# A change to a kernel

A Trainium2 kernel in raw Bass. Each change is traced through the code before it is run; then its result is given, and at the end why.

## The inputs

The reference program's inputs, by name, type and shape:

~~~text
L0_attn_x: float32 [2, 1024, 256]
L0_attn_Wqk: float32 [256, 256]
L0_attn_bqk: float32 [256]
L0_attn_Wv: float32 [256, 256]
L0_attn_bv: float32 [256]
L0_attn_Wu: float32 [256, 256]
L0_attn_bu: float32 [256]
L0_attn_Wo: float32 [256, 256]
L0_attn_bo: float32 [256]
L0_attn_ln_g: float32 [256]
L0_attn_ln_b: float32 [256]
L0_ffn_gate_w: float32 [8, 256]
L0_ffn_w1: float32 [8, 512, 256]
L0_ffn_w2: float32 [8, 256, 512]
L0_ffn_w3: float32 [8, 512, 256]
~~~

## The kernel

This version passes the check below. Parts that the changes do not touch are left out, as marked.

~~~python
import math
from contextlib import ExitStack
import concourse.bass as bass
from concourse import mybir
F32 = mybir.dt.float32
F16 = mybir.dt.float16
I32 = mybir.dt.int32
ALU = mybir.AluOpType
ACT = mybir.ActivationFunctionType
AX = mybir.AxisListType
P = 128
D = 256
KD = D // P
TOKENS = 2048
BATCHES = 2
TT = TOKENS // P
TB = TT // BATCHES
NP = TT // 2
HD = 16
E = 8
I = 512
IC = I // P
TOPK = 2
ST = TOPK * TOKENS // P + E - 1
PADS = ST - TOPK * TOKENS // P
WCOLS = 2 * KD * I + IC * D
W1, W3, W2 = 0, KD * I, 2 * KD * I
ROW = D + 2
AC = E + 4 * D
GATE, WU, WQ, WO = 0, E, E + D, E + 3 * D
SCALE = 64.0
K_SCALE = SCALE
V_SCALE = 2.0 * SCALE
KV_SCALE = 1.0 / K_SCALE
# ... lines 35 to 41 stand in the diff
    with ctx:
        def sb(name, shape, dt=F32):
            return ctx.enter_context(nc.sbuf_tensor(name, shape, dt))
        def psum(name):
            return ctx.enter_context(nc.psum_tensor(name, [P, 512], F32))
        def sem(name):
            return ctx.enter_context(nc.semaphore(name))
        def view(base, start, shape, dt=F32):
            n = 1
            for s in shape:
                n *= s
            words = n if dt != F16 else n // 2
            v = base[:, start:start + words]
            if dt != F32:
                v = v.bitcast(dt)
            if len(shape) == 2:
                v = v.rearrange("p (a b) -> p a b", b=shape[1])
            if len(shape) == 3:
                v = v.rearrange("p (a b c) -> p a b c", b=shape[1], c=shape[2])
            return v
        regions = sb("regions", [P, (E + 2) * WCOLS])
        w16 = regions[:, 0:E * WCOLS].bitcast(F16).rearrange("p (e h c) -> p e h c", e=E, h=2)
        attn32 = view(regions, 9 * WCOLS, [KD * AC])
        wa16 = sb("wa16", [P, 2, KD * AC], F16)
        area = sb("area", [P, TT * D])
        xrow = sb("xrow", [P, TT, ROW])
        xT = sb("xT", [P, TT, 2 * KD, P], F16)
        uT = xT[:, :, :, :].rearrange("p t c i -> p (t c i)").bitcast(F32)
        kT = sb("kT", [P, TT, 2 * KD, P], F16)
        xn32 = kT[:, :, :, :].rearrange("p t c i -> p (t c i)").bitcast(F32).rearrange("p (t d) -> p t d", d=D)
# ... lines 72 to 83 left out
        before = sb("before", [P, E, E])
        step128 = sb("step128", [P, TT])
        tile_no = sb("tile_no", [P, ST])
        pad_no = sb("pad_no", [P, PADS])
        stats = sb("stats", [P, TT, 6])
        mv = sb("mv", [P, TT, 2])
        rstd = sb("rstd", [P, TT])
        m16 = sb("m16", [P, TT, E], F16)
        slot = sb("slot", [P, TOPK, TT], I32)
        gap_in = sb("gap_in", [P, TT])
        gate2 = sb("gate2", [P, TT])
        warm = sb("warm", [P, 1])
        padslot = sb("padslot", [P, PADS], I32)
        tile_expert = sb("tile_expert", [P, ST], I32)
# ... lines 98 to 101 left out
        shift = sb("shift", [P, TT])
        kv32 = [view(area, 512 * r, [2 * D]) for r in range(CH)]
        krow = view(area, 2048, [CH, 2 * D], F16)
        n32 = view(area, 512, [2, D])
        n16 = view(area, 1024, [2, 2 * D], F16)
        yT = view(area, 1536, [KD, 2 * P])
        z32 = view(area, 2048, [KD * 2 * P])
        z16 = view(area, 2560, [2, KD * 2 * P], F16)
        fin = view(area, 3072, [2, D])
        stats2 = view(area, 3584, [2, 6])
        mv2 = view(area, 3600, [2, 2])
        rstd2 = view(area, 3608, [2])
        stage = regions[:, E * WCOLS:(E + 2) * WCOLS]
        xg = [view(stage, 256 * r, [2 * KD, P], F16) for r in range(4)]
        meta = [view(stage, 1024 + 4 * r, [2]) for r in range(4)]
        s32 = [view(stage, 1040 + 512 * r, [I]) for r in range(2)]
        h32 = [view(stage, 2064 + 512 * r, [I]) for r in range(2)]
        h16 = [view(stage, 3088 + 512 * r, [2, I], F16) for r in range(2)]
        ysb = [view(stage, 4112 + 256 * r, [D]) for r in range(2)]
        hT = [view(stage, 4624 + 512 * r, [2 * IC, P], F16) for r in range(2)]
        bank = [psum(f"bank{i}") for i in range(8)]
        ps_gate, ps_route = bank[0], bank[1]
        ps_qv, ps_kv = bank[2:4] + bank[6:8], bank[4:6]
        ps_x, ps_u = ps_qv, bank[0:2]
        ps_a, ps_b = bank[0:2], bank[2:4]
        ps_y = bank[4:6]
# ... lines 128 to 134 stand in the diff
        pool_const = sem("pool_const")
        consts_ready = sem("consts_ready")
        log_scale_set = sem("log_scale_set")
        qv_bias_loaded = sem("qv_bias_loaded")
        bias_hi = sem("bias_hi")
        bias_scaled = sem("bias_scaled")
        bias_lo = sem("bias_lo")
        warm_done = sem("warm_done")
        attn_hi = sem("attn_hi")
        attn_lo = sem("attn_lo")
# ... lines 145 to 150 stand in the diff
        mv_done = sem("mv_done")
        rstd_done = sem("rstd_done")
# ... lines 153 to 158 stand in the diff
        scores_done = sem("scores_done")
        route_step = sem("route_step")
        gap_ready = sem("gap_ready")
        gexp_ready = sem("gexp_ready")
        mask_ready = sem("mask_ready")
        ranks_done = sem("ranks_done")
        gate_ready = sem("gate_ready")
        slot_ready = sem("slot_ready")
        scattered1 = [sem(f"scattered1_{g}") for g in range(TT // CH)]
        pads_scattered = sem("pads_scattered")
        gate2_placed = sem("gate2_placed")
# ... lines 170 to 172 left out
        exps_ready = sem("exps_ready")
        kv32_ready = sem("kv32_ready")
# ... lines 175 to 216 left out
            eng.wait_ge(semaphore, value)
            eng.sem_inc(held, 1)
        x_tiles = x.rearrange("(t p) d -> p t d", p=P)
        out_pairs = out[0:TOKENS, :].rearrange("(i j p) d -> p i j d", j=2, p=P)
        slot_tiles = slots.rearrange("(s p) c -> p s c", p=P)
        slots16 = slots.bitcast(F16).rearrange("(s p) c -> s p c", p=P)
        xrow16 = xrow[:, :, 0:D].bitcast(F16)
        def loops(make):
            make(0, 0)
            return [(1, NP // BATCHES, 0), (NP // BATCHES, NP, 1)]
        block = ctx.enter_context(nc.Block())
# ... lines 228 to 235 stand in the diff
            def load_expert(e):
                sp.dma_start(regions[:, (e + 2) * WCOLS:(e + 3) * WCOLS], wexp[e]).then_inc(raw_loaded[e], 16)
            for e in range(E - 1):
                load_expert(e)
            sp.wait_ge(attn_lo, 1 + KD)
            load_expert(E - 1)
            def transpose_k(g):
                sp.wait_ge(kl_ready, CH * (g + 1))
                sp.dma_start_transpose(kT[:, CH * g:CH * (g + 1), :, :].rearrange("p t c i -> p (t c) i"),
                                       krow[:, :, :].rearrange("p t d -> p (t d)")).then_inc(kT_done, 16)
            transpose_k(0)
            sp.dma_start(out[0:TOKENS, :], x).then_inc(base_written, 16)
            sp.wait_ge(consts_ready, 1)
            sp.dma_start(out[TOKENS:TOKENS + P, :], padrow[:, 0:D]).then_inc(base_written, 16)
            transpose_k(1)
            transpose_k(2)
            for g in range(TT // CH):
                sp.wait_ge(scattered1[g], 16 * CH)
            sp.wait_ge(pads_scattered, 16 * PADS)
            sp.wait_ge(scattered2, 16 * TT)
            sp.wait_ge(w_lo, E - 2)
            def load_x(t, r, first=False):
                if not first:
                    hold(sp, b_done, t - 3)
                sp.dma_start_transpose(
                    xg[r], slots16[bass.ds(t, 1), :, 0:2 * D].rearrange("a p c -> (a p) c")
                ).then_inc(xg_loaded[r], 16)
            def slot_step(t, r, first=False, more=True):
                r2 = r % 2
                hold(sp, hl_ready, t + 1)
                if not (first and r < 2):
                    hold(sp, y_done, t - 1)
                sp.dma_start_transpose(hT[r2], h16[r2][:, :, :].rearrange("p h i -> p (h i)")
                                       ).then_inc(hT_done[r2], 16)
                if more:
                    load_x(t + 3, (r + 3) % 4, first and r == 0)
                if not first:
                    hold(sp, y_added, 16 * (t - 3))
                sp.dma_start(meta[r], slot_tiles[:, bass.ds(t, 1), D:ROW].rearrange("p a c -> p (a c)")
# ... lines 275 to 281 left out
            with sp.Fori(1, NP) as i:
                for r in range(4):
                    slot_step(4 * i + r, r)
            for t in range(4 * NP, ST):
                slot_step(t, t % 4, more=t + 3 < ST)
            sp.wait_ge(y_added, 16 * ST)
            sp.wait_ge(fin_added, 16 * NP)
        @block.gpsimd
        def _(pool):
# ... lines 291 to 294 left out
            g.memset(before[:], 1.0).then_inc(pool_const, 1)
            g.memset(padrow[:], 0.0).then_inc(pool_const, 1)
            g.memset(ones[:], 1.0).then_inc(pool_const, 1)
            g.iota(rev[:], pattern=[[-1, E]], base=E, channel_multiplier=0,
                   allow_small_or_imprecise_dtypes=True).then_inc(pool_const, 1)
            g.iota(step128[:], pattern=[[P, TT]], base=0, channel_multiplier=0,
                   allow_small_or_imprecise_dtypes=True).then_inc(pool_const, 1)
            g.iota(tile_no[:], pattern=[[1, ST]], base=0, channel_multiplier=0,
                   allow_small_or_imprecise_dtypes=True).then_inc(pool_const, 1)
            g.iota(pad_no[:], pattern=[[P, PADS]], base=0, channel_multiplier=1,
                   allow_small_or_imprecise_dtypes=True).then_inc(pool_const, 1)
            g.iota(xrow[:, :, D:D + 1].bitcast(I32), pattern=[[P, TT], [0, 1]], base=0,
                   channel_multiplier=1).then_inc(pool_const, 1)
            g.iota(row_no[:], pattern=[[0, 1]], base=0, channel_multiplier=1,
                   allow_small_or_imprecise_dtypes=True).then_inc(pool_const, 1)
            pool.wait_ge(pool_const, 12)
            g.affine_select(out=ident[:], in_=ident[:], compare_op=ALU.not_equal, fill=1.0, base=0,
                            pattern=[[-1, P]], channel_multiplier=1).then_inc(pool_const, 1)
            g.affine_select(out=strict[:], in_=strict[:], compare_op=ALU.is_gt, fill=0.0, base=0,
                            pattern=[[1, P]], channel_multiplier=-1).then_inc(pool_const, 1)
            g.affine_select(out=before[:], in_=before[:], compare_op=ALU.is_gt, fill=0.0, base=0,
                            pattern=[[1, E], [-1, E]], channel_multiplier=0).then_inc(pool_const, 1)
            blocks = kv_mask[:, :].rearrange("p (g d) -> p g d", d=HD)
            g.affine_select(out=blocks, in_=blocks, compare_op=ALU.is_ge, fill=0.0, base=0,
                            pattern=[[-HD, P // HD], [0, HD]], channel_multiplier=1).then_inc(pool_const, 1)
            g.iota(padrow[:, D:D + 1].bitcast(I32), pattern=[[0, 1]], base=TOKENS,
                   channel_multiplier=1).then_inc(pool_const, 1)
            pool.wait_ge(pool_const, 17)
            g.affine_select(out=blocks, in_=blocks, compare_op=ALU.is_ge, fill=0.0, base=HD - 1,
                            pattern=[[HD, P // HD], [0, HD]], channel_multiplier=-1).then_inc(consts_ready, 1)
            pool.wait_ge(qv_bias_loaded, 16)
            g.tensor_scalar(qv_bias[:, 0:D], qv_bias[:, 0:D], SCALE, SCALE, ALU.mult, ALU.add
# ... lines 327 to 333 stand in the diff
            pool.wait_ge(bias_hi, 1)
# ... lines 335 to 349 stand in the diff
            pool.wait_ge(slot_ready, 2)
            for c in range(PADS):
                scatter(padslot[:, c:c + 1], padrow[:]).then_inc(pads_scattered, 16)
            for c in range(TT // CH):
                pool.wait_ge(scattered1[c], 16 * CH)
                g.tensor_copy(xrow[:, CH * c:CH * (c + 1), D + 1:D + 2],
                              gate2[:, CH * c:CH * (c + 1)].unsqueeze(2)).then_inc(gate2_placed, 1)
                pool.wait_ge(gate2_placed, c + 1)
                for t in range(CH * c, CH * (c + 1)):
                    scatter(slot[:, 1, t:t + 1], xrow[:, t, :]).then_inc(scattered2, 16)
            def add_expert(t, r, r2):
                hold(pool, y_ready, t + 1)
                g.indirect_dma_start(out, bass.IndirectOffsetOnAxis(ap=meta[r][:, 0:1].bitcast(I32), axis=0),
                                     ysb[r2], None, compute_op=ALU.add).then_inc(y_added, 16)
                pool.wait_ge(y_added, 16 * (t + 1))
            def add_attention(p):
                hold(pool, fin_ready, p + 1)
                g.dma_start(out_pairs[:, bass.ds(p, 1), :, :].rearrange("p a j d -> p (a j) d"), fin,
                            accum_op=ALU.add).then_inc(fin_added, 16)
# ... lines 369 to 377 left out
            for t in range(4 * NP, ST):
                add_expert(t, t % 4, t % 2)
        @block.scalar
        def _(act):
            a = nc.scalar
            act.wait_ge(log_scale_set, 1)
            a.activation(warm[:], log_scale[:], ACT.Exp).then_inc(warm_done, 1)
            act.wait_ge(bias_scaled, 2)
            a.activation(qv_bias16[:], qv_bias[:], ACT.Copy).then_inc(bias_hi, 1)
            def x_hi(t):
                act.wait_ge(xn_ready, t + 1)
                a.activation(xrow16[:, t, 0:D], xn32[:, t, :], ACT.Copy).then_inc(xh_ready, 1)
            def xT_out(t):
                act.wait_ge(x_turned, t + 1)
                a.activation(xT[:, t, :, :].rearrange("p c i -> p (c i)"), ps_x[t % CH][:],
                             ACT.Copy).then_inc(xT_act, 1)
            for t in range(CH):
                x_hi(t)
            for t in range(CH):
                xT_out(t)
            act.wait_ge(attn_loaded, 16)
            a.activation(wa16[:, 0, :], attn32, ACT.Copy, scale=SCALE).then_inc(attn_hi, 1)
# ... lines 400 to 410 stand in the diff
                act.wait_ge(raw_loaded[e], 16)
# ... lines 412 to 420 stand in the diff
            def exps(i, first=False, tiles=range(CH)):
                for r in tiles:
                    t = CH * i + r
                    act.wait_ge(qv_done, t + 1)
                    if not first:
                        act.wait_ge(kl_ready, t + 1 - CH)
                        act.wait_ge(kv_mm, t + 1 - CH)
                    a.activation(kv32[r][:, 0:D], ps_qv[r][:, 0:D], ACT.Exp, bias=log_scale[:, 0:1],
                                 scale=1.0 / SCALE).then_inc(exps_ready, 1)
                    a.activation(kv32[r][:, D:2 * D], ps_qv[r][:, D:2 * D], ACT.Tanh, scale=0.5 / SCALE
                                 ).then_inc(exps_ready, 1)
            def halves(i, first=False):
                if not first:
                    act.wait_ge(kT_done, 16 * i)
                for r in range(CH):
                    t = CH * i + r
                    act.wait_ge(kv32_ready, 2 * (t + 1))
                    a.activation(krow[:, r, 0:D], kv32[r][:, 0:D], ACT.Copy, bias=-SCALE
                                 ).then_inc(kh_ready, 1)
                    a.activation(kv32[r][:, 0:D], kv32[r][:, 0:D], ACT.Copy, bias=-SCALE
                                 ).then_inc(kh_ready, 1)
            def kv_halves(b):
                act.wait_ge(kvm_ready, 2 * (b + 1))
                a.activation(kv16[:, b, 0, :], kvm[:, :, :].rearrange("p c d -> p (c d)"), ACT.Copy
                             ).then_inc(kv_hi, 1)
            def u_out(p):
                act.wait_ge(u_done, p + 1)
                if p == 0:
                    act.wait_ge(bias_loaded, 32)
                for c in range(KD):
                    a.activation(uT[:, (p * KD + c) * 2 * P:(p * KD + c + 1) * 2 * P],
# ... lines 452 to 469 stand in the diff
            halves(2)
            kv_halves(0)
# ... lines 472 to 484 stand in the diff
                act.wait_ge(a_done, t + 1)
                wait(act, h_ready, t - 1)
                a.activation(s32[r2], ps_a[r2][:], ACT.Silu, scale=1.0 / SCALE).then_inc(s_ready, 1)
            def h_hi(t, r2, visit2):
                act.wait_ge(h_ready, t + 1)
                wait(act, hT_done[r2], 16 * visit2)
                a.activation(h16[r2][:, 0, :], h32[r2], ACT.Copy).then_inc(hh_ready, 1)
            def y_out(t, r, r2, visit):
                act.wait_ge(y_done, t + 1)
                act.wait_ge(meta_loaded[r], 16 * (visit + 1))
                wait(act, y_added, 16 * (t - 1))
                a.activation(ysb[r2], ps_y[r2][:, 0:D], ACT.Copy, scale=meta[r][:, 1:2]
                             ).then_inc(y_ready, 1)
            def u_gates(p):
                pair = uT[:, bass.ds(p * KD * 2 * P, KD * 2 * P)]
                if isinstance(p, int) and p == 0:
                    act.wait_ge(uT_ready, KD * NP)
                a.activation(pair, pair, ACT.Silu).then_inc(gates_ready, 1)
            def n_hi(p):
                act.wait_ge(n_ready, 2 * (p + 1))
                wait(act, nT_done, p)
                a.activation(n16[:, :, 0:D], n32, ACT.Copy).then_inc(nh_ready, 1)
            def y_norm(p):
                act.wait_ge(nT_done, p + 1)
                wait(act, z_ready, p)
                for c in range(KD):
                    a.activation(yT[:, c, :], ps_c0[:, c * 2 * P:(c + 1) * 2 * P], ACT.Identity,
                                 bias=par[:, 2, c:c + 1], scale=par[:, 1, c:c + 1]).then_inc(yT_ready, 1)
            def z_hi(p):
                act.wait_ge(z_ready, p + 1)
                wait(act, f_done, p)
                a.activation(z16[:, 0, :], z32, ACT.Copy).then_inc(zh_ready, 1)
# ... lines 517 to 541 left out
            for t in range(4 * NP, ST):
# ... lines 543 to 545 left out
            for t in range(ST - 2, ST):
                y_out(t, t % 4, t % 2, t // 4)
        @block.vector
        def _(dve):
            v = nc.vector
            v.memset(log_scale[:], math.log(SCALE) - 1.0).then_inc(log_scale_set, 1)
            def rsqrt(y, var, ve, sq, eps, done, call):
                n = [RSQRT_OPS * call]
                def link(instruction):
                    n[0] = n[0] + 1
                    instruction.then_inc(done, 1)
                    dve.wait_ge(done, n[0])
                link(v.tensor_scalar(ve, var, eps, None, ALU.add))
                link(v.tensor_scalar(y.bitcast(I32), ve.bitcast(I32), -0.5, float(0x5f3759df),
                                     ALU.mult, ALU.add))
                for _ in range(NEWTON):
                    link(v.tensor_tensor(sq, y, y, ALU.mult))
                    link(v.scalar_tensor_tensor(sq, sq, -0.5, ve, ALU.mult, ALU.mult))
# ... lines 564 to 569 stand in the diff
                    v.bn_aggr(mv[:, t, :], stats[:, t, :]).then_inc(mv_done, 1)
                dve.wait_ge(mv_done, t0 + n)
                rsqrt(rstd[:, t0:t0 + n], mv[:, t0:t0 + n, 1:2].rearrange("p t a -> p (t a)"),
                      newton[:, 0, t0:t0 + n], newton[:, 1, t0:t0 + n], EPS, rstd_done, call)
                v.scalar_tensor_tensor(shift[:, t0:t0 + n], mv[:, t0:t0 + n, 0:1].rearrange("p t a -> p (t a)"),
                                       -1.0, rstd[:, t0:t0 + n], ALU.mult, ALU.mult).then_inc(shift_ready, 1)
            def rows(t0, n):
                for t in range(t0, t0 + n):
                    v.tensor_scalar(xn32[:, t, :], area[:, t * D:(t + 1) * D], rstd[:, t:t + 1], shift[:, t:t + 1],
                                    ALU.mult, ALU.add).then_inc(xn_ready, 1)
            def attn_part(chunks, c0, c1):
                def cols(u):
# ... lines 582 to 609 stand in the diff
                    n *= s
# ... lines 611 to 627 stand in the diff
            padf = tmp([PADS, E])
            padn = tmp([PADS])
            def per_tile(u):
                return u.unsqueeze(2).broadcast_to([P, TT, E])
            def per_expert(u):
                return u.unsqueeze(1).broadcast_to([P, TT, E])
            dve.wait_ge(consts_ready, 1)
            dve.wait_ge(scores_done, TT)
            sc = ps_gate[:, 0:TT * E].rearrange("p (t e) -> p t e", e=E)
            chain(v.tensor_reduce(first, sc, AX.X, ALU.max))
            chain(v.tensor_tensor(hit1, sc, per_tile(first), ALU.is_equal))
            chain(v.tensor_tensor(pick, hit1, per_expert(rev[:]), ALU.mult))
            chain(v.tensor_reduce(i1, pick, AX.X, ALU.max))
            chain(v.tensor_tensor(hit1, per_expert(rev[:]), per_tile(i1), ALU.is_equal))
            chain(v.scalar_tensor_tensor(sc2, hit1, -BIG, sc, ALU.mult, ALU.add))
            chain(v.tensor_reduce(second, sc2, AX.X, ALU.max))
            v.tensor_tensor(gap_in[:], second, first, ALU.subtract).then_inc(gap_ready, 1)
            chain(v.tensor_tensor(hit2, sc2, per_tile(second), ALU.is_equal))
            chain(v.tensor_tensor(pick, hit2, per_expert(rev[:]), ALU.mult))
# ... lines 647 to 652 stand in the diff
                                  step128[:].unsqueeze(1).broadcast_to([P, E, TT]), ALU.is_gt))
            chain(v.tensor_reduce(tiles, over, AX.X, ALU.add))
            chain(v.tensor_tensor(sums, before[:], tiles.unsqueeze(1).broadcast_to([P, E, E]), ALU.mult))
            chain(v.tensor_reduce(base, sums, AX.X, ALU.add))
            chain(v.scalar_tensor_tensor(dest, per_expert(base), float(P),
                                         ps_route[:, 0:TT * E].rearrange("p (t e) -> p t e", e=E),
                                         ALU.mult, ALU.add))
            chain(v.tensor_tensor(part, hits, dest.rearrange("p t e -> p (t e)").unsqueeze(1).broadcast_to(
                [P, TOPK, TT * E]), ALU.mult))
# ... lines 662 to 693 stand in the diff
                    dve.wait_ge(kh_ready, 2 * (t + 1))
                    v.tensor_tensor(krow[:, r, D:2 * D], kv32[r][:, 0:D], krow[:, r, 0:D],
                                    ALU.subtract).then_inc(kl_ready, 1)
            def kv_blocks(b):
                dve.wait_ge(kv_mm, TB * (b + 1))
                if b > 0:
                    dve.wait_ge(kv_ready, b)
                for c in range(KD):
                    v.tensor_tensor(kvm[:, c, :], ps_kv[c][:, 0:P], kv_mask[:], ALU.mult
                                    ).then_inc(kvm_ready, 1)
            def kv_lo(b):
# ... lines 705 to 711 stand in the diff
            kv_maps(1)
            expert_lo(3)
            k_lo(1)
            expert_lo(4)
            kv_maps(2)
            kv_blocks(0)
            expert_lo(5)
            k_lo(2)
            kv_lo(0)
            expert_lo(6)
            kv_maps(3)
# ... lines 723 to 726 left out
            def h_mul(t, r2):
# ... lines 728 to 730 left out
                v.scalar_tensor_tensor(h32[r2], ps_b[r2][:], 1.0 / SCALE, s32[r2],
                                       ALU.mult, ALU.mult).then_inc(h_ready, 1)
            def h_lo(t, r2):
                dve.wait_ge(hh_ready, t + 1)
                v.tensor_tensor(h16[r2][:, 1, :], h32[r2], h16[r2][:, 0, :], ALU.subtract
                                ).then_inc(hl_ready, 1)
            def center(p):
# ... lines 738 to 746 left out
                for j in range(2):
                    v.tensor_scalar(n32[:, j, :], ps_c1[:, j * D:(j + 1) * D], mv2[:, j, 0:1],
                                    rstd2[:, j:j + 1], ALU.subtract, ALU.mult).then_inc(n_ready, 1)
            def n_lo(p):
                dve.wait_ge(nh_ready, p + 1)
                v.tensor_tensor(n16[:, :, D:2 * D], n32, n16[:, :, 0:D], ALU.subtract
                                ).then_inc(nl_ready, 1)
            def z_mul(p):
                dve.wait_ge(yT_ready, 2 * (p + 1))
                dve.wait_ge(gates_ready, p + 1)
                v.tensor_tensor(z32, yT[:, :, :].rearrange("p c t -> p (c t)"),
                                uT[:, bass.ds(p * KD * 2 * P, KD * 2 * P)], ALU.mult).then_inc(z_ready, 1)
            def z_lo(p):
                dve.wait_ge(zh_ready, p + 1)
                v.tensor_tensor(z16[:, 1, :], z32, z16[:, 0, :], ALU.subtract).then_inc(zl_ready, 1)
            def finish(p):
                dve.wait_ge(f_done, p + 1)
                wait(dve, fin_added, 16 * p)
                v.scalar_tensor_tensor(fin, ps_c1[:, :].rearrange("p (j d) -> p j d", d=D), 1.0 / SCALE,
                                       o_bias[:].unsqueeze(1).broadcast_to([P, 2, D]),
                                       ALU.mult, ALU.add).then_inc(fin_ready, 1)
# ... lines 768 to 781 left out
                finish(p)
            dve.wait_ge(w_lo, E - 1)
            dve.wait_ge(kT_done, 16 * (TT // CH))
            for lo, hi, b in loops(step):
                with dve.Fori(lo, hi) as p:
                    step(p, b)
            for t in range(4 * NP, ST):
                h_mul(t, t % 2)
                h_lo(t, t % 2)
        @block.tensor
        def _(pe):
# ... lines 793 to 799 stand in the diff
                    last = mm(ps_x[t % CH][:, c * P:(c + 1) * P], xrow16[:, t, c * P:(c + 1) * P], ident[:],
# ... lines 801 to 810 stand in the diff
                    for n, (w, d) in enumerate(PASSES):
                        last = mm(ps_gate[:, t * E:(t + 1) * E], xT[:, t, KD * d + k, :],
                                  wa16[:, w, k * AC + GATE:k * AC + GATE + E],
                                  start=(k == 0 and n == 0), stop=(k == KD - 1 and n == 2))
                last.then_inc(scores_done, 1)
            pe.wait_ge(consts_ready, 1)
            for t in range(TT):
                turn_x(t)
                if t == CH + 2:
                    pe.wait_ge(attn_lo, 1)
                if t >= CH + 2:
# ... lines 822 to 824 left out
            def qv(t):
                r = t % CH
                wait(pe, kv32_ready, 2 * (t + 1 - CH))
                mm(ps_qv[r][:], ones[0:2, :], qv_bias16[:], start=True, stop=False)
                for k in range(KD):
                    for n, (w, d) in enumerate(PASSES):
                        last = mm(ps_qv[r][:], xT[:, t, KD * d + k, :],
                                  wa16[:, w, k * AC + WQ:k * AC + WQ + 2 * D],
# ... lines 833 to 847 left out
            def kv(t):
# ... lines 849 to 851 left out
                pe.wait_ge(kv32_ready, 2 * (t + 1))
                if t == TB:
                    pe.wait_ge(kvm_ready, KD)
                for c in range(KD):
                    last = mm(ps_kv[c][:, 0:P], kv32[r][:, c * P:(c + 1) * P],
                              kv32[r][:, D + c * P:D + (c + 1) * P], start=start, stop=stop,
# ... lines 858 to 860 left out
                qv(t)
            def u_proj(p):
                if p == 0:
                    pe.wait_ge(slot_ready, 3)
                if p >= 2:
                    pe.wait_ge(uT_ready, 2 * (p - 1))
                for c in range(KD):
                    for k in range(KD):
                        at = k * AC + WU + c * P
                        for n, (w, d) in enumerate(PASSES):
                            last = mm(ps_u[p % 2][:, c * 2 * P:(c + 1) * 2 * P].rearrange("p (j i) -> p j i", j=2),
# ... lines 872 to 884 stand in the diff
                e = expert_of(t)
                pe.wait_ge(xg_loaded[r], 16 * (visit + 1))
                for bank_, col, done, taken in ((ps_a[r2], W1, a_done, s_ready), (ps_b[r2], W3, b_done, h_ready)):
                    wait(pe, taken, t - 1)
                    for k in range(KD):
                        at = col + k * I
                        for n, (w, d) in enumerate(PASSES):
                            last = mm(bank_[:], xg[r][:, KD * d + k, :],
                                      w16[:, bass.ds(e, 1), w, at:at + I].rearrange("p a c -> p (a c)"),
                                      start=(k == 0 and n == 0), stop=(k == KD - 1 and n == 2))
                    last.then_inc(done, 1)
            def down(t, r2, visit2):
# ... lines 897 to 899 left out
                for c in range(IC):
                    at = W2 + c * D
                    for n, (w, d) in enumerate(PASSES):
                        last = mm(ps_y[r2][:, 0:D], hT[r2][:, IC * d + c, :],
                                  w16[:, bass.ds(e, 1), w, at:at + D].rearrange("p a c -> p (a c)"),
# ... lines 905 to 926 left out
            def project(p):
                pe.wait_ge(zl_ready, p + 1)
                for j in range(2):
                    for c in range(KD):
                        at = c * AC + WO
                        for n, (w, d) in enumerate(PASSES):
                            last = mm(ps_c1[:, j * D:(j + 1) * D],
                                      z16[:, d, c * 2 * P + j * P:c * 2 * P + (j + 1) * P],
                                      wa16[:, w, at:at + D],
                                      start=(c == 0 and n == 0), stop=(c == KD - 1 and n == 2))
                last.then_inc(f_done, 1)
            def step(p, b):
# ... lines 939 to 947 left out
                hidden(t + 1, 1, 1, p)
                if rest:
                    down(t - 1, 1, 2 * p - 1)
                hidden(t + 2, 2, 0, p)
                down(t, 0, 2 * p)
                if rest:
                    turn(p)
                hidden(t + 3, 3, 1, p)
                if not rest:
                    turn(p)
# ... lines 958 to 964 stand in the diff
                with pe.Fori(lo, hi) as p:
                    step(p, b)
            for t in range(4 * NP, ST):
                hidden(t, t % 4, t % 2, t // 4)
                down(t - 2, t % 2, (t - 2) // 2)
            for t in range(ST - 2, ST):
                down(t, t % 2, t // 2)
def kernel(**inputs):
    import numpy as np
    import concourse.bacc as bacc
    from concourse.bass_utils import run_bass_kernel_spmd
# ... lines 976 to 979 left out
    rows = [get("ffn_gate_w").T, get("attn_Wu"), get("attn_Wqk"), get("attn_Wv"), get("attn_Wo")]
    wattn = np.concatenate(rows, axis=1).reshape(KD, P, AC).transpose(1, 0, 2).reshape(P, KD * AC)
# ... lines 982 to 998 left out
~~~

## The check

Each version is built for the chip and then run in the instruction-level simulator with its race detector on. The run must end, and the outputs must be finite and agree with the reference within bounds. A version can fail by a data race, a semaphore race, a deadlock, NaN or inf, wrong values, a read of memory that it has not written, or a refusal by the build. The simulator fills memory that was never written with NaN and refuses most reads of bytes that still belong to an earlier tile.

## Change 1, to the kernel above

~~~diff
--- before.py
+++ after.py
@@ -35,7 +35,13 @@
 EPS = 1e-5
 BIG = 1e30
 CH = 4
+XM = CH + (TT - CH) // 2
+DVE_TURNED = (5, 8, 11, 14)
+DVE_LO = 13
+POOL_COLS = W2
 NEWTON = 3
+ROUTE_WORDS = 3 * TT * E + 2 * TOPK * TT * E + 6 * TT + TOPK * TT + E * TT + 5 * E + E * E \
+    + ST * (E - 1) + ST + PADS * E + PADS
 RSQRT_OPS = 2 + 3 * NEWTON
 def build(nc, x, wattn, wexp, params, bias_rows, out):
     ctx = ExitStack()
@@ -128,7 +134,8 @@
         ps_c0, ps_c1 = bank[6], bank[7]
         slots = nc.dram_tensor("slots", [ST * P, ROW], F32, kind="Internal").ap()
         x_first = sem("x_first")
-        x_rest = sem("x_rest")
+        x_mid = sem("x_mid")
+        x_last = sem("x_last")
         attn_loaded = sem("attn_loaded")
         bias_loaded = sem("bias_loaded")
         raw_loaded = [sem(f"raw_loaded{e}") for e in range(E)]
@@ -145,6 +152,7 @@
         w_hi = sem("w_hi")
         w_scaled = sem("w_scaled")
         w_lo_pool = sem("w_lo_pool")
+        w_lo_0 = sem("w_lo_0")
         w_lo = sem("w_lo")
         shift_ready = sem("shift_ready")
         st_done = sem("st_done")
@@ -153,6 +161,7 @@
         xn_ready = sem("xn_ready")
         xh_ready = sem("xh_ready")
         xl_ready = sem("xl_ready")
+        xl_dve = sem("xl_dve")
         x_turned = sem("x_turned")
         xT_act = sem("xT_act")
         xT_dve = sem("xT_dve")
@@ -228,8 +237,9 @@
         @block.sync
         def _(sp):
             sp.dma_start(view(area, 0, [CH, D]), x_tiles[:, 0:CH, :]).then_inc(x_first, 16)
+            sp.dma_start(view(area, CH * D, [XM - CH, D]), x_tiles[:, CH:XM, :]).then_inc(x_mid, 16)
+            sp.dma_start(view(area, XM * D, [TT - XM, D]), x_tiles[:, XM:TT, :]).then_inc(x_last, 16)
             sp.dma_start(qv_bias[:], bias_rows[0:2 * D].partition_broadcast(2)).then_inc(qv_bias_loaded, 16)
-            sp.dma_start(view(area, CH * D, [TT - CH, D]), x_tiles[:, CH:TT, :]).then_inc(x_rest, 16)
             sp.dma_start(attn32, wattn).then_inc(attn_loaded, 16)
             sp.dma_start(par[:], params).then_inc(bias_loaded, 16)
             sp.dma_start(o_bias[:], bias_rows[2 * D:3 * D].partition_broadcast(P)).then_inc(bias_loaded, 16)
@@ -327,7 +337,7 @@
                             ).then_inc(bias_scaled, 1)
             g.tensor_scalar(qv_bias[:, D:2 * D], qv_bias[:, D:2 * D], SCALE, None, ALU.mult
                             ).then_inc(bias_scaled, 1)
-            for t in range(TT):
+            for t in range(DVE_LO):
                 pool.wait_ge(xh_ready, t + 1)
                 g.tensor_tensor(xrow16[:, t, D:2 * D], xn32[:, t, :], xrow16[:, t, 0:D],
                                 ALU.subtract).then_inc(xl_ready, 1)
@@ -335,15 +345,14 @@
             g.tensor_scalar(qv_bias32[:], qv_bias16[:], row_no[:, 0:1], None, ALU.mult).then_inc(bias_lo, 1)
             pool.wait_ge(bias_lo, 1)
             g.tensor_tensor(qv_bias16[:], qv_bias[:], qv_bias32[:], ALU.subtract).then_inc(bias_lo, 1)
-            for n in range(2):
-                part = slice(n * WCOLS // 2, (n + 1) * WCOLS // 2)
-                pool.wait_ge(w_scaled, n + 1)
-                g.tensor_tensor(w16[:, 0, 1, part], regions[:, 2 * WCOLS:3 * WCOLS][:, part],
-                                w16[:, 0, 0, part], ALU.subtract).then_inc(w_lo_pool, 1)
+            pool.wait_ge(w_scaled, 1)
+            g.tensor_tensor(w16[:, 0, 1, 0:POOL_COLS], regions[:, 2 * WCOLS:2 * WCOLS + POOL_COLS],
+                            w16[:, 0, 0, 0:POOL_COLS], ALU.subtract).then_inc(w_lo_pool, 1)
             def scatter(index, row):
                 return g.indirect_dma_start(slots, bass.IndirectOffsetOnAxis(ap=index, axis=0), row, None)
             pool.wait_ge(slot_ready, 1)
-            pool.wait_ge(xl_ready, TT)
+            pool.wait_ge(xl_ready, DVE_LO)
+            pool.wait_ge(xl_dve, TT - DVE_LO)
             pool.wait_ge(gate_ready, 2)
             for t in range(TT):
                 scatter(slot[:, 0, t:t + 1], xrow[:, t, :]).then_inc(scattered1[t // CH], 16)
@@ -400,11 +409,12 @@
             x_hi(CH)
             x_hi(CH + 1)
             x_hi(CH + 2)
-            for t in range(CH, TT, 2):
-                for more in (t + 3, t + 4):
+            for t in range(CH, TT):
+                for more in (2 * t - 1, 2 * t):
                     if more < TT:
                         x_hi(more)
-                xT_out(t)
+                if t not in DVE_TURNED:
+                    xT_out(t)
             def raw(e):
                 return regions[:, (e + 2) * WCOLS:(e + 3) * WCOLS]
             def hi(e):
@@ -412,9 +422,8 @@
                 a.activation(w16[:, e, 0, :], raw(e), ACT.Copy, scale=SCALE).then_inc(w_hi, 1)
             hi(0)
             act.wait_ge(w_hi, 1)
-            for n in range(2):
-                part = raw(0)[:, n * WCOLS // 2:(n + 1) * WCOLS // 2]
-                a.activation(part, part, ACT.Copy, scale=SCALE).then_inc(w_scaled, 1)
+            part = raw(0)[:, 0:POOL_COLS]
+            a.activation(part, part, ACT.Copy, scale=SCALE).then_inc(w_scaled, 1)
             act.wait_ge(gap_ready, 1)
             a.activation(gate2[:], gap_in[:], ACT.Exp, scale=1.0 / SCALE).then_inc(gexp_ready, 1)
             hi(1)
@@ -452,18 +461,21 @@
                                  ps_u[p % 2][:, c * 2 * P:(c + 1) * 2 * P], ACT.Identity,
                                  bias=par[:, 0, c:c + 1], scale=1.0 / SCALE).then_inc(uT_ready, 1)
             exps(0, first=True, tiles=range(CH - 1))
-            act.wait_ge(w_lo_pool, 2)
+            act.wait_ge(w_lo_pool, 1)
+            act.wait_ge(w_lo_0, 1)
             hi(2)
             exps(0, first=True, tiles=range(CH - 1, CH))
             halves(0, first=True)
+            u_out(0)
+            u_out(1)
             act.wait_ge(w_lo, 1)
             hi(3)
             exps(1)
             act.wait_ge(w_lo, 2)
             hi(4)
             halves(1)
-            u_out(0)
-            u_out(1)
+            u_out(2)
+            u_out(3)
             act.wait_ge(w_lo, 3)
             hi(5)
             exps(2)
@@ -472,13 +484,13 @@
             act.wait_ge(w_lo, 4)
             hi(6)
             exps(3)
-            u_out(2)
-            u_out(3)
+            u_out(4)
+            u_out(5)
             act.wait_ge(w_lo, 5)
             hi(7)
             halves(3)
-            for p in range(NP // 2, NP):
-                u_out(p)
+            u_out(6)
+            u_out(7)
             a.activation(warm[:], log_scale[:], ACT.Silu).then_inc(warm_done, 1)
             kv_halves(1)
             def silu(t, r2):
@@ -564,6 +576,10 @@
                     link(v.scalar_tensor_tensor(y, sq, 1.5, y, ALU.add, ALU.mult))
             def norm(t0, n, call):
                 for t in range(t0, t0 + n):
+                    if t == CH:
+                        dve.wait_ge(x_mid, 16)
+                    if t == XM:
+                        dve.wait_ge(x_last, 16)
                     v.bn_stats(stats[:, t, :], area[:, t * D:(t + 1) * D]).then_inc(st_done, 1)
                 for t in range(t0, t0 + n):
                     dve.wait_ge(st_done, t + 1)
@@ -582,28 +598,49 @@
                     return u.rearrange("p (k c) -> p k c", c=AC)[:, chunks, c0:c1]
                 v.scalar_tensor_tensor(cols(wa16[:, 1, :]), cols(attn32), SCALE, cols(wa16[:, 0, :]),
                                        ALU.mult, ALU.subtract).then_inc(attn_lo, 1)
+            def x_lo_dve(t):
+                dve.wait_ge(xh_ready, t + 1)
+                v.tensor_tensor(xrow16[:, t, D:2 * D], xn32[:, t, :], xrow16[:, t, 0:D],
+                                ALU.subtract).then_inc(xl_dve, 1)
+            def xT_out_dve(t):
+                dve.wait_ge(x_turned, t + 1)
+                v.tensor_copy(xT[:, t, :, :].rearrange("p c i -> p (c i)"), ps_x[t % CH][:]
+                              ).then_inc(xT_dve, 1)
             dve.wait_ge(x_first, 16)
             norm(0, CH, 0)
             dve.wait_ge(shift_ready, 1)
             rows(0, CH)
-            dve.wait_ge(x_rest, 16)
             norm(CH, TT - CH, 1)
             dve.wait_ge(shift_ready, 2)
             rows(CH, TT - CH)
             dve.wait_ge(attn_hi, 1)
             attn_part(slice(0, KD), 0, E)
-            for t in range(CH + 1, TT, 2):
-                dve.wait_ge(x_turned, t + 1)
-                v.tensor_copy(xT[:, t, :, :].rearrange("p c i -> p (c i)"), ps_x[t % CH][:]
-                              ).then_inc(xT_dve, 1)
-                if (t - CH) // 2 < KD:
-                    chunk = (t - CH) // 2
-                    attn_part(slice(chunk, chunk + 1), E, AC)
+            for n in range(TT - DVE_LO):
+                xT_out_dve(DVE_TURNED[n])
+                x_lo_dve(DVE_LO + n)
+                if n < KD:
+                    attn_part(slice(n, n + 1), E, AC)
+            for t in DVE_TURNED[TT - DVE_LO:]:
+                xT_out_dve(t)
             def expert_lo(e):
                 dve.wait_ge(w_hi, e + 1)
                 v.scalar_tensor_tensor(w16[:, e, 1, :], regions[:, (e + 2) * WCOLS:(e + 3) * WCOLS], SCALE,
                                        w16[:, e, 0, :], ALU.mult, ALU.subtract).then_inc(w_lo, 1)
-            at = [TT * D // 2]
+            def k_map(t):
+                r = t % CH
+                dve.wait_ge(exps_ready, 2 * t + 1)
+                v.scalar_tensor_tensor(kv32[r][:, 0:D], kv32[r][:, 0:D], SCALE, ps_qv[r][:, 0:D],
+                                       ALU.min, ALU.max).then_inc(kv32_ready, 1)
+            def v_map(t):
+                r = t % CH
+                dve.wait_ge(exps_ready, 2 * t + 2)
+                v.scalar_tensor_tensor(kv32[r][:, D:2 * D], kv32[r][:, D:2 * D], 1.0,
+                                       ps_qv[r][:, D:2 * D], ALU.add, ALU.mult).then_inc(kv32_ready, 1)
+            def kv_maps(i):
+                for t in range(CH * i, CH * (i + 1)):
+                    k_map(t)
+                    v_map(t)
+            at = [TT * D - ROUTE_WORDS]
             def tmp(shape):
                 n = 1
                 for s in shape:
@@ -611,17 +648,19 @@
                 at[0] += n
                 return view(area, at[0] - n, shape)
             count = [0]
-            def chain(instruction):
+            def chain(instruction, meanwhile=None, t=0):
                 count[0] += 1
                 instruction.then_inc(route_step, 1)
+                if meanwhile:
+                    meanwhile(t)
                 dve.wait_ge(route_step, count[0])
             sc2, pick, dest = [tmp([TT, E]) for _ in range(3)]
             hits, part = [tmp([TOPK, TT * E]) for _ in range(2)]
             hit1, hit2 = [hits[:, k, :].rearrange("p (t e) -> p t e", e=E) for k in range(TOPK)]
             first, second, i1, i2, gap, ge1 = [tmp([TT]) for _ in range(6)]
             slotf = tmp([TOPK, TT])
+            over = tmp([E, TT])
             tiles, base, end, lower, freed = [tmp([E]) for _ in range(5)]
-            over = tmp([E, TT])
             sums = tmp([E, E])
             expf = tmp([ST, E - 1])
             expn = tmp([ST])
@@ -647,6 +686,15 @@
             chain(v.tensor_reduce(i2, pick, AX.X, ALU.max))
             chain(v.tensor_tensor(hit2, per_expert(rev[:]), per_tile(i2), ALU.is_equal))
             v.tensor_tensor(m16[:], hit1, hit2, ALU.add).then_inc(mask_ready, 1)
+            dve.wait_ge(w_hi, 1)
+            v.scalar_tensor_tensor(w16[:, 0, 1, POOL_COLS:WCOLS],
+                                   regions[:, 2 * WCOLS + POOL_COLS:3 * WCOLS], SCALE,
+                                   w16[:, 0, 0, POOL_COLS:WCOLS], ALU.mult, ALU.subtract).then_inc(w_lo_0, 1)
+            dve.wait_ge(gexp_ready, 1)
+            chain(v.tensor_scalar(ge1, gate2[:], SCALE, SCALE, ALU.mult, ALU.add))
+            chain(v.reciprocal(gap, ge1))
+            v.tensor_copy(xrow[:, :, D + 1:D + 2], gap.unsqueeze(2)).then_inc(gate_ready, 1)
+            v.tensor_tensor(gate2[:], gate2[:], gap, ALU.mult).then_inc(gate_ready, 1)
             dve.wait_ge(ranks_done, 1)
             total = ps_route[:, TT * E:TT * E + E]
             chain(v.tensor_tensor(over, total.unsqueeze(2).broadcast_to([P, E, TT]),
@@ -662,32 +710,19 @@
             chain(v.tensor_reduce(slotf.rearrange("p k t -> p (k t)"),
                                   part.rearrange("p k (t e) -> p (k t) e", e=E), AX.X, ALU.add))
             v.tensor_copy(slot[:], slotf).then_inc(slot_ready, 1)
-            dve.wait_ge(gexp_ready, 1)
-            chain(v.tensor_scalar(ge1, gate2[:], SCALE, SCALE, ALU.mult, ALU.add))
-            chain(v.reciprocal(gap, ge1))
-            v.tensor_copy(xrow[:, :, D + 1:D + 2], gap.unsqueeze(2)).then_inc(gate_ready, 1)
-            v.tensor_tensor(gate2[:], gate2[:], gap, ALU.mult).then_inc(gate_ready, 1)
-            chain(v.tensor_tensor(sums, before[:], total.unsqueeze(1).broadcast_to([P, E, E]), ALU.mult))
-            chain(v.tensor_reduce(lower, sums, AX.X, ALU.add))
-            chain(v.scalar_tensor_tensor(freed, base, float(P), lower, ALU.mult, ALU.subtract))
+            chain(v.tensor_tensor(sums, before[:], total.unsqueeze(1).broadcast_to([P, E, E]), ALU.mult), k_map, 0)
+            chain(v.tensor_reduce(lower, sums, AX.X, ALU.add), v_map, 0)
+            chain(v.scalar_tensor_tensor(freed, base, float(P), lower, ALU.mult, ALU.subtract), k_map, 1)
             chain(v.tensor_tensor(padf, pad_no[:].unsqueeze(2).broadcast_to([P, PADS, E]),
-                                  freed.unsqueeze(1).broadcast_to([P, PADS, E]), ALU.is_ge))
-            chain(v.tensor_tensor(padf, padf, total.unsqueeze(1).broadcast_to([P, PADS, E]), ALU.mult))
-            chain(v.tensor_reduce(padn, padf, AX.X, ALU.add))
+                                  freed.unsqueeze(1).broadcast_to([P, PADS, E]), ALU.is_ge), v_map, 1)
+            chain(v.tensor_tensor(padf, padf, total.unsqueeze(1).broadcast_to([P, PADS, E]), ALU.mult), k_map, 2)
+            chain(v.tensor_reduce(padn, padf, AX.X, ALU.add), v_map, 2)
             v.tensor_tensor(padslot[:], padn, pad_no[:], ALU.add).then_inc(slot_ready, 1)
-            chain(v.tensor_tensor(end, base, tiles, ALU.add))
+            chain(v.tensor_tensor(end, base, tiles, ALU.add), k_map, 3)
             chain(v.tensor_tensor(expf, end[:, 0:E - 1].unsqueeze(1).broadcast_to([P, ST, E - 1]),
-                                  tile_no[:].unsqueeze(2).broadcast_to([P, ST, E - 1]), ALU.is_le))
+                                  tile_no[:].unsqueeze(2).broadcast_to([P, ST, E - 1]), ALU.is_le), v_map, 3)
             chain(v.tensor_reduce(expn, expf, AX.X, ALU.add))
             v.tensor_copy(tile_expert[:], expn).then_inc(slot_ready, 1)
-            def kv_maps(i):
-                for r in range(CH):
-                    t = CH * i + r
-                    dve.wait_ge(exps_ready, 2 * (t + 1))
-                    v.scalar_tensor_tensor(kv32[r][:, 0:D], kv32[r][:, 0:D], SCALE, ps_qv[r][:, 0:D],
-                                           ALU.min, ALU.max).then_inc(kv32_ready, 1)
-                    v.scalar_tensor_tensor(kv32[r][:, D:2 * D], kv32[r][:, D:2 * D], 1.0,
-                                           ps_qv[r][:, D:2 * D], ALU.add, ALU.mult).then_inc(kv32_ready, 1)
             def k_lo(i):
                 for r in range(CH):
                     t = CH * i + r
@@ -705,7 +740,6 @@
                 dve.wait_ge(kv_hi, b + 1)
                 v.tensor_tensor(kv16[:, b, 1, :], kvm[:, :, :].rearrange("p c d -> p (c d)"),
                                 kv16[:, b, 0, :], ALU.subtract).then_inc(kv_ready, 1)
-            kv_maps(0)
             expert_lo(1)
             k_lo(0)
             expert_lo(2)
@@ -793,7 +827,10 @@
             mm = nc.tensor.matmul
             PASSES = ((0, 0), (0, 1), (1, 0))
             def turn_x(t):
-                pe.wait_ge(xl_ready, t + 1)
+                if t < DVE_LO:
+                    pe.wait_ge(xl_ready, t + 1)
+                else:
+                    pe.wait_ge(xl_dve, t + 1 - DVE_LO)
                 if t >= CH:
                     wait_xT(t - CH)
                 for c in range(2 * KD):
@@ -801,10 +838,10 @@
                               start=True, stop=True)
                 last.then_inc(x_turned, 1)
             def wait_xT(t):
-                if t > CH and t % 2 == 1:
-                    pe.wait_ge(xT_dve, (t - CH + 1) // 2)
+                if t in DVE_TURNED:
+                    pe.wait_ge(xT_dve, DVE_TURNED.index(t) + 1)
                 else:
-                    pe.wait_ge(xT_act, t + 1 if t < CH else CH + (t - CH) // 2 + 1)
+                    pe.wait_ge(xT_act, t + 1 - sum(u < t for u in DVE_TURNED))
             def score(t):
                 wait_xT(t)
                 for k in range(KD):
@@ -872,13 +909,16 @@
                                       wa16[:, w, at:at + P], xT[:, 2 * p:2 * p + 2, KD * d + k, :],
                                       start=(k == 0 and n == 0), stop=(k == KD - 1 and n == 2))
                 last.then_inc(u_done, 1)
+            u_proj(0)
+            u_proj(1)
             for g in range(TT // CH):
                 for t in range(CH * g, CH * (g + 1)):
                     if t + CH < TT:
                         qv(t + CH)
                     kv(t)
-                u_proj(2 * g)
-                u_proj(2 * g + 1)
+                if g + 1 < TT // CH:
+                    u_proj(2 * g + 2)
+                    u_proj(2 * g + 3)
             def expert_of(t):
                 return pe.value_load(tile_expert[0:1, bass.ds(t, 1)], min_val=0, max_val=E - 1)
             def hidden(t, r, r2, visit):
@@ -958,7 +998,8 @@
                 down(t + 1, 1, 2 * p)
                 project(p)
             pe.wait_ge(slot_ready, 3)
-            pe.wait_ge(w_lo_pool, 2)
+            pe.wait_ge(w_lo_pool, 1)
+            pe.wait_ge(w_lo_0, 1)
             pe.wait_ge(w_lo, E - 1)
             pe.wait_ge(uT_ready, 2 * NP)
             for lo, hi, b in loops(step):
~~~

### Trace

1. The diff, in order.
 - Constants: `XM` = 4 + 12//2 = 10, `DVE_TURNED`, `DVE_LO` = 13, `POOL_COLS` = W2 = 2048, `ROUTE_WORDS`.
 - Semaphores: `x_mid`, `x_last`, `w_lo_0` and `xl_dve` are new; `x_rest` goes.
 - SP: x is loaded in three pieces, and `qv_bias` is loaded after them.
 - Pool: low halves of x for t < 13 only; one low-half op on expert 0, columns 0:2048.
 - Pool scatter: waits on both x semaphores.
 - ACT: new `x_hi`/`xT_out` order, one `w_scaled`, a wait on `w_lo_0`, earlier `u_out`.
 - DVE: waits inside `norm`, `x_lo_dve`, `xT_out_dve`, expert 0 tail, gate block moved up, `k_map`/`v_map` woven into `chain`, scratch moved in `area`.
 - PE: `turn_x`, `wait_xT`, earlier `u_proj`, final waits.

2. x loads. Tiles 0:4, 4:10 and 10:16 cover `area` words 0:1024, 1024:2560 and 2560:4096. `norm(4, 12, 1)` waits `x_mid` at t = 4 and `x_last` at t = 10, each before the `bn_stats` that reads the piece. `rows` follows both. Pool still waits `qv_bias_loaded`, so the moved bias load is ordered.

3. High halves of x. ACT issues `x_hi` 0..3, then 4, 5, 6. The loop then gives t=4: 7, 8; t=5: 9, 10; t=6: 11, 12; t=7: 13, 14; t=8: 15. The order is ascending, so `xh_ready >= t+1` names the right tile for Pool (0..12) and DVE (13..15).

4. Can the turns deadlock? DVE runs turned 5, low 13, turned 8, low 14, turned 11, low 15, turned 14. `turn_x(13)` needs `xl_dve` 1, after `x_turned` 6. `turn_x(14)` needs 2, after `x_turned` 9. `turn_x(15)` needs 3, after `x_turned` 12, and `wait_xT(11)`, which is `xT_dve` 3. Every dependency points to an earlier turn. The ACT counts are: t=4 gives 5, t=6 gives 6, t=15 gives 12, and ACT makes 12 copies. `attn_lo` still reaches 3, because `if n < KD` holds for n = 0 and 1.

5. Expert 0. `w16` expert e lies at words e*3072, and raw expert 0 at 2*3072, so `hi(2)` overwrites raw(0). ACT scales raw columns 0:2048 in place and Pool subtracts there. DVE reads the unscaled 2048:3072 and multiplies by `SCALE`. The ranges are disjoint and the value is right. Before `hi(2)`, ACT waits `w_lo_pool` 1 and `w_lo_0` 1, both readers. PE waits both as well before the expert loop.

6. Does the scratch fit? 384 + 512 + 96 + 32 + 128 + 40 + 64 + 273 + 39 + 56 + 7 = 1631 words, so it starts at 4096 − 1631 = 2465. The `tmp` calls sum to the same and end at 4096. `kv32` takes 0:2048, so the woven maps touch no scratch.

7. `krow` is 2048:3072 and overlaps the scratch. `halves(0)` now runs during the chain. The r = 0 and r = 1 writes are 2048:2176 and 2304:2432, below 2465. The r = 2 write, 2560:2688, needs `kv32_ready` 6 and covers `sc2` (2465:2593) and `pick` (2593:2721). The r = 3 write, 2816:2944, needs 8 and covers `dest` and `hits`. All four were last read no later than the `part` product, whose `chain` wait precedes `k_map(0)`. The `m16` read of `hits` precedes `ranks_done` through `mask_ready`. `base`, `tiles`, `freed`, `padf` and `expf` all start above 3489. No live word is hit.

8. Gate block. `gexp_ready` comes from ACT after `gap_ready`, which was posted earlier. `ge1` and `gap` are chained, and Pool still waits `gate_ready` 2 before it scatters.

9. Do the woven maps lock up? `k_map(3)` needs `exps_ready` 7, which ACT gives after `w_lo_pool`, `w_lo_0` and `hi(2)`. Pool reaches `w_lo_pool` without `slot_ready`, and DVE posts `w_lo_0` before `ranks_done`. No cycle forms.

10. `u_proj` and `u_out`. `uT` pair p overlays xT tiles 2p and 2p+1. `u_proj(0)` and `u_proj(1)` follow qv 0..3 on PE. After group g, qv has reached tile 4g+7, and pairs 2g+2 and 2g+3 are tiles 4g+4..4g+7. So `u_done` follows the last xT read. Banks 0 and 1 are protected by `slot_ready` 3, after the last `total` read. `u_proj(2)` needs `uT_ready` 2, from `u_out(0)` before `hi(3)`. `u_proj(4)` needs 6, from `u_out(2)` before `hi(5)`. `u_proj(6)` needs 10, from `u_out(4)` after `exps(3)`, whose qv 12..15 precede it on PE. No cycle.

11. `k_map` waits `2 * t + 1`, where `kv_maps` waited `2 * (t + 1)`. Can ACT's Tanh of the same tile run beside it? Yes. The Tanh reads `ps_qv[r][:, D:2 * D]` while DVE reads `ps_qv[r][:, 0:D]`, in the same bank. In `kv_maps(1)`, t = 4, DVE may start at `exps_ready` 9 while the Tanh that makes it 10 is running. No byte is shared: the SBUF writes are `kv32[r][:, 0:D]` and `[:, D:2*D]`, and both PSUM accesses are reads. As an ordinary data race the pair is clean. As a bank matter it is not: the Trainium skill's PSUM page says two engines on one bank and quadrant collide even when both only read and the columns differ, and that colliding reads return wrong data on the chip. No printed line orders the pair.

12. Next use of those banks. `qv(t+4)` waits `kv32_ready` 2(t+1), after both maps, and `v_map` waits for the Tanh. No write meets a read there. `halves` and `kv` also wait for both maps.

13. Weighing. Dataflow, counts, overlays and lock order close. The riskiest access is `k_map` beside the Tanh. The bytes are kept apart by the column slices and no write enters the bank, but nothing orders the pair on the bank. If the race detector counts two reads of a bank, this fails as a bank conflict; if it asks for a write in the pair, nothing remains. A pass is forecast with a narrow margin, with a bank conflict as the alternative.

Verdict before the run: it passes the check (chance of passing: 56 in 100).

### Result

The version failed with a data race.

~~~text
PsumBankConflict: PSUM bank conflict (core 0): DVE READ(bank2) and the earlier Activation READ(bank2) both use PSUM bank 2, partitions 0-31, and nothing orders them: the earlier instruction is Activation instruction #37 and engine DVE is only synchronized with Activation instructions through #36.
Prior Instruction I-768 : ACT Activation out=[dt.float32@area_set+256:[[4096, 128], [1, 256]]] in=[dt.float32@bank2_set+256:[[512, 128], [1, 256]], 0, 0.0078125, 0] func=ActivationFunctionType.Tanh  update:S[exps_ready]++1
Current Instruction I-1456 : DVE TensorScalarPtr wait:S[exps_ready]>=1 out=[dt.float32@area_set:[[4096, 128], [1, 256]]] in=[dt.float32@area_set:[[4096, 128], [1, 256]], 64, dt.float32@bank2_set:[[512, 128], [1, 256]]] op0=AluOpType.min reverse0=False op1=AluOpType.max reverse1=False apply_transpose=False is_tensor_scalar_addr=False is_scalar_tensor_tensor=True is_tensor_tensor_scan=False negate_second_output=False  update:S[kv32_ready]++1
~~~

## Trying a fix

Step 11 already names this pair. The message's `exps_ready` >= 1 is the wait of `k_map(0)`; the Tanh on bank2 is Activation #37, while that wait covers only #36, the Exp. A repair has to order every `k_map` after its tile's Tanh.

~~~diff
--- before.py
+++ after.py
@@ -629,5 +629,5 @@
             def k_map(t):
                 r = t % CH
-                dve.wait_ge(exps_ready, 2 * t + 1)
+                dve.wait_ge(exps_ready, 2 * t + 2)
                 v.scalar_tensor_tensor(kv32[r][:, 0:D], kv32[r][:, 0:D], SCALE, ps_qv[r][:, 0:D],
                                        ALU.min, ALU.max).then_inc(kv32_ready, 1)
~~~

With `2 * t + 2` both ACT reads of the tile's bank precede both DVE reads, in the woven calls and in `kv_maps` alike. ACT issues each Tanh directly after its Exp with no wait between, so no lock cycle is added. Counts of `kv32_ready` and the scratch layout stay as they were. The remaining risk is a second conflict hidden behind the first, in the reordered `u_proj`, the turns or the overlay of `krow`; their printed waits appear to close. Chance of passing: 88 in 100.

The patched version passed the check.

The run confirms that `2 * t + 2` removes the reported conflict and that no other fault shows in the check; the patched version was not run on a chip. It cures the fault with no more order than the bank needs. The words "has to" in the section on the fix say too much: making the Tanh wait for its tile's `k_map` would order the two reads as well. Given up is the overlap of each `k_map` with its own tile's Tanh; the rest of the change stays. `kv_maps` calls the same `k_map`, so no further place needs mending. The equal wait in `v_map` is now redundant and harmless.

## Why change 1 failed

The deciding rule is in the Trainium skill's PSUM page: two engines on one bank and quadrant need an order, although both only read and the columns differ. Before the change, `dve.wait_ge(exps_ready, 2 * (t + 1))` in `kv_maps` stood ahead of both maps and covered the Tanh. A chip would be exposed too: the skill reports `PSUM_COLLISION` and mostly wrong data for ScalarE and VectorE reads that overlap there.

The trace in hindsight. Step 11 found the pair and stated the rule, reads against reads included; step 13 then left open whether the race detector counts them. Its forecast of a pass leaned on "no write enters the bank", which is true but does not decide the matter.

Step 11 took t = 4 as its example; the first case is t = 0, woven into the chain, which is the one reported.

Step 12 says no write meets a read, which holds, but asks only about writes. Step 9 still holds for the patched version with 8 in place of 7 for `k_map(3)`: ACT issues the Tanh right after the Exp, with no wait between. The pass bears that out. The sum in step 6 recounts to 1631.

To carry over. When a change splits one wait over several increments into earlier ones, check which other engine's access to the same PSUM bank and quadrant the last increment covered; two reads there at disjoint columns still need an order.
